# A change to a kernel

A Trainium2 kernel in raw Bass. Each change is traced through the code before it is run; then its result is given, and at the end why.

## The inputs

The reference program's inputs, by name, type and shape:

~~~text
x: float32 [2, 1024, 256]
ctx_1024: float32 [2, 77, 256]
mask_Bx1xS2_if1: int32 [2, 1, 77]
L0_attn_w_attn: float32 [256, 768]
L0_attn_b_attn: float32 [768]
L0_attn_w_proj: float32 [256, 256]
L0_attn_b_proj: float32 [256]
L0_xattn_Wq: float32 [256, 256]
L0_xattn_bq: float32 [256]
L0_xattn_Wk: float32 [256, 256]
L0_xattn_bk: float32 [256]
L0_xattn_Wv: float32 [256, 256]
L0_xattn_bv: float32 [256]
L0_xattn_Wo: float32 [256, 256]
L0_xattn_bo: float32 [256]
L0_ffn_centroids: float32 [8, 256]
L0_ffn_ln_g: float32 [8, 256]
L0_ffn_ln_b: float32 [8, 256]
L0_ffn_w1: float32 [8, 1024, 256]
L0_ffn_b1: float32 [8, 1024]
L0_ffn_w2: float32 [8, 256, 1024]
L0_ffn_b2: float32 [8, 256]
L1_attn_W_qkv: float32 [256, 3072]
L1_attn_b_qkv: float32 [3072]
L1_attn_W_out: float32 [1024, 256]
L1_attn_b_out: float32 [256]
L1_xattn_w_q: float32 [256, 256]
L1_xattn_b_q: float32 [256]
L1_xattn_w_k: float32 [256, 256]
L1_xattn_b_k: float32 [256]
L1_xattn_w_v: float32 [256, 256]
L1_xattn_b_v: float32 [256]
L1_xattn_w_o: float32 [256, 256]
L1_xattn_b_o: float32 [256]
L1_ffn_ln1_w: float32 [256]
L1_ffn_ln2_w: float32 [256]
L1_ffn_wq: float32 [256, 256]
L1_ffn_wk: float32 [256, 256]
L1_ffn_wv: float32 [256, 256]
L1_ffn_wo: float32 [256, 256]
L1_ffn_gate_w: float32 [8, 256]
L1_ffn_w1: float32 [8, 512, 256]
L1_ffn_w2: float32 [8, 256, 512]
L1_ffn_w3: float32 [8, 512, 256]
~~~

## The kernel

This version passes the check below. Parts that the changes do not touch are left out, as marked.

~~~python
import numpy as np
import concourse.bass as bass
from concourse import mybir
from contextlib import ExitStack
F32 = mybir.dt.float32
BF16 = mybir.dt.bfloat16
I32 = mybir.dt.int32
ALU = mybir.AluOpType
ACT = mybir.ActivationFunctionType
AX = mybir.AxisListType
B, S, D = 2, 1024, 256
T = B * S
P = 128
NT = T // P
KD = D // P
C = 256
NC = T // C
CT = C // P
SC = 77
HEADS = 16
E = 8
R = 256
# ... lines 23 to 25 left out
def two_halves(eng, n, step):
    step((0, 0, 0), None)
    step((1, 1, 0), (0, 0, 0))
    with eng.Fori(0, n // 2 - 1) as i:
        step((2 * i + 2, 0, i + 1), (2 * i + 1, 1, i))
        step((2 * i + 3, 1, i + 1), (2 * i + 2, 0, i + 1))
    step(None, (n - 1, 1, n // 2 - 1))
def two_halves_late(eng, n, step):
    step((0, 0, 0), None)
    for g in range(3):
        step((g + 1, (g + 1) % 2, (g + 1) // 2), (g, g % 2, g // 2))
# ... lines 37 to 42 stand in the diff
    step((1, 1, 0), (0, 0, 0), None)
# ... lines 44 to 59 left out
def wait(eng, sem, value):
    if not isinstance(value, int) or value > 0:
        eng.wait_ge(sem, value)
class Stage:
    def __init__(self, nc, name):
        self.nc, self.name, self.ctx, self.sems = nc, name, ExitStack(), []
# ... lines 66 to 72 left out
    def sb(self, name, shape, dt=F32):
        return self.ctx.enter_context(self.nc.sbuf_tensor(f"{self.name}_{name}", shape, dt))
    def ps(self, name, shape, dt=F32):
        return self.ctx.enter_context(self.nc.psum_tensor(f"{self.name}_{name}", shape, dt))
    def sem(self, name):
        self.sems.append(self.nc.alloc_semaphore(name=f"{self.name}_{name}"))
        return self.sems[-1]
    def block(self):
        return self.nc.Block()
def setup_stage(nc, G, x):
    with Stage(nc, "init") as st:
# ... lines 84 to 86 left out
        with st.block() as block:
# ... lines 88 to 108 left out
            def _(dve):
                dve.wait_ge(shaped, 5)
                dve.tensor_copy(G["identb"][:], G["ident"][:])
# ... lines 112 to 118 stand in the diff
    n_units = len(units)
    n_rot = n_units if rope else 0
# ... lines 121 to 124 left out
    SETS = [list(range(s, min(s + 4, n_units))) for s in range(0, n_units, 4)]
    NS = len(SETS)
    USET = len(SETS[0]) if SETS else 0
# ... lines 128 to 131 left out
    with Stage(nc, tag) as st:
# ... lines 133 to 137 left out
        wfs = st.sb("wf", [P, KD, nf]) if nf else None
        bfs = st.sb("bf", [P, nf // P]) if bf is not None else None
        fsc = st.sb("fscale", [P, KD]) if fscale is not None else None
        wvs = st.sb("wv", [P, KD, v_cols]) if wv is not None else None
        bvs = st.sb("bv", [P, v_cols]) if bv is not None else None
# ... lines 143 to 154 left out
        sd = st.sb("sd", [P, CT, 1])
# ... lines 156 to 161 stand in the diff
        HPG = v_cols // hd if wv is not None else 0
# ... lines 163 to 171 left out
        pu_ready, act_free, dve_free = st.sem("proj_ready"), st.sem("proj_free_act"), st.sem("proj_free_dve")
# ... lines 173 to 176 left out
        loads, first_loads = [], []
# ... lines 178 to 198 left out
        def set_buffer(piece, s):
            c, p, r = piece
            return (p, r) if NS == 1 else (s % 2, c * (NS // 2) + s // 2)
# ... lines 202 to 241 left out
        with st.block() as block:
            @block.sync
            def _(sp):
                for dst, src in first_loads:
                    sp.dma_start(dst, src).then_inc(first_ld, 16)
                def step(front, back):
                    if front and attn:
                        c, p, r = front
                        wait(sp, y_ready, c - 1)
                        if narrow:
                            view = attn[0].rearrange("(k e) o f t -> e k o f t", e=2)
                            for e in range(2):
                                sp.dma_start(ot[p][64 * e:64 * (e + 1), :, :],
                                             view[e, :, bass.ds(r, 1), :, C * p:C * (p + 1)].rearrange(
                                                 "k o f t -> f (k o) t")).then_inc(o_ld[p], 16)
                        else:
                            sp.dma_start(ot[p][:], attn[0][:, bass.ds(c * C, C)].rearrange("(k p) t -> p k t", p=P)
                                         ).then_inc(o_ld[p], 16)
                    if not back:
                        for dst, src in loads:
                            sp.dma_start(dst, src).then_inc(w_ld, 16)
                    elif wide is not None:
                        store_sets(sp, back)
                        store_values(sp, back)
# ... lines 266 to 269 left out
                    sp.wait_ge(first_ld, n_first_loads)
# ... lines 271 to 277 stand in the diff
                        store_sets(pool, back)
                    if middle:
                        store_values(pool, middle)
# ... lines 281 to 345 left out
            def _(act):
                def step(front, back):
# ... lines 348 to 353 left out
                    if back:
# ... lines 355 to 357 left out
                        for s in range(NS):
                            b, uses = set_buffer(back, s)
                            us = SETS[s]
                            if rope:
                                wait(act, rotated, c - 1)
                                for n in range(2 * n_units):
                                    act.wait_ge(pu_ready, c * NU + n + 1)
                                    m = n // 2 + n % 2 * n_units
                                    act.activation((swapped if n % 2 else straight)[p][:, n // 2, :],
                                                   psP[(p * NU + n) % RP][:, 0:C], ACT.Identity, bias=bfs[:, m:m + 1]
                                                   ).then_inc(act_free, 1)
# ... lines 369 to 374 stand in the diff
                                    act.wait_ge(pu_ready, c * NU + u + 1)
                                    slot = (p * NU + u) % RP
                                    bias = bfs[:, u:u + 1] if bf is not None else 0.0
                                    act.activation(fo[b][:, i, :], psP[slot][:, 0:C], ACT.Identity if bf is not None
                                                   else ACT.Copy, bias=bias).then_inc(act_free, 1)
# ... lines 380 to 393 left out
            def _(dve):
# ... lines 395 to 417 left out
                def step(front, middle, back):
# ... lines 419 to 461 left out
                    if back:
# ... lines 463 to 465 left out
                        for s in range(NS):
                            b, uses = set_buffer(back, s)
                            if rope:
                                dve.wait_ge(act_free, (c + 1) * 2 * n_units)
# ... lines 470 to 473 left out
                                dve.tensor_tensor(fo[b][:], straight[p][:], swapped[p][:], ALU.add
# ... lines 475 to 480 stand in the diff
                                dve.wait_ge(act_free, c * n_units + SETS[s][-1] + 1)
                            dve.tensor_copy(parts[b][:, :, 0, :], fo[b][:])
# ... lines 483 to 489 left out
                    if middle and n_rows_units:
                        c, p, r = middle
                        if isinstance(c, int) and c == 0:
                            dve.wait_ge(w_ld, n_loads)
                        if wv is not None:
                            wait(dve, v_out[p], r * 16 * CT)
                        if n_rows_units:
# ... lines 497 to 517 left out
def context_stage(nc, G, tag, ctxT, layers, mask, mask_out):
    W = B * SC
    NL = len(layers)
# ... lines 521 to 525 left out
        parts = [st.sb(f"parts{l}", [P, KD, 3, W], BF16) for l in range(NL)]
# ... lines 527 to 531 left out
        loaded, ready, stored, done = st.sem("loaded"), st.sem("ready"), st.sem("stored"), st.sem("done")
# ... lines 533 to 605 left out
Q_PARTS = (0, 0, 1, 1, 0, 2)
# ... lines 607 to 611 left out
def attention_stage(nc, G, tag, *, q, k, v, o, causal=False, cross=False, mask=None, sums=None):
    H, hd = 4, 16
    n_groups = (HEADS // H) * B
    KT = [(0, SC)] if cross else [(i * P, P) for i in range(S // P)]
    NK = SC if cross else S
    QT = S // P
# ... lines 618 to 622 left out
    NS = len(units1)
# ... lines 624 to 628 left out
    VC = H * (hd + 1)
# ... lines 630 to 637 left out
        qs = [st.sb(f"qs{p}", [P, 2, H, 512], BF16) for p in range(3)]
        ks = [st.sb(f"ks{p}", [P, H, SC] if cross else [P, 2, H, 512], BF16) for p in range(3)]
        vs = [st.sb(f"vs{p}", [P, VT, H, hd + 1]) for p in range(3)]
        pr = [st.sb(f"probs{r}", [P, H, 512]) for r in range(RING)]
        osb = [st.sb(f"osb{p}", [P, S]) for p in range(3)]
# ... lines 643 to 647 left out
            rec = st.sb("rec", [P, S])
        on = [st.sb(f"on{p}", [P, S]) for p in range(3)]
        if sums is not None:
            sm, inv = st.sb("sums", [P, H * S // P]), st.sb("inverses", [P, H * S // P])
# ... lines 652 to 658 left out
        ld = [st.sem(f"loaded{p}") for p in range(3)]
        mld = [[st.sem(f"max_placed{p}{w}") for w in range(n_turns)] for p in range(3)]
        if sums is not None:
            sums_out, sums_in = st.sem("sums_out"), st.sem("sums_in")
            inv_out, inv_in = st.sem("inverses_out"), st.sem("inverses_in")
        ones_set = [st.sem("first_ones_set"), st.sem("other_ones_set")]
# ... lines 665 to 667 left out
        st_ready, ex_done, pv_done = st.sem("cols_ready"), st.sem("exp_done"), st.sem("pv_done")
        o_copied = st.sem("out_copied")
        o_turned, q_done, o_back = st.sem("out_turned"), st.sem("out_q_done"), st.sem("out_turned_back")
        n_st = 1 if cross else H
        rec_done, o_done = st.sem("sums_inverted"), st.sem("out_done")
        stored = [st.sem(f"stored{p}") for p in range(3)]
        n_ld = 2 * len(Q_PARTS) + (mask is not None) + 1
# ... lines 675 to 697 left out
                def exchange(g, p):
                    sp.wait_ge(o_copied, g + 1)
                    sp.dma_start(sums[0, p].rearrange("(h t) -> h t", h=H), osb[p][hd:P:32, :]).then_inc(sums_out, 16)
                    sp.wait_ge(sums_out, 16 * (g + 1))
                    sp.dma_start(sm[:], sums[0, p].rearrange("(p x) -> p x", p=P)).then_inc(sums_in, 16)
                    sp.wait_ge(rec_done, g + 1)
                    sp.dma_start(sums[1, p].rearrange("(p x) -> p x", p=P), inv[:]).then_inc(inv_out, 16)
                    sp.wait_ge(inv_out, 16 * (g + 1))
                    wait(sp, o_done, g)
                    for h in range(H):
                        sp.dma_start(rec[32 * h:32 * h + hd, :], sums[1, p, h * S:(h + 1) * S].partition_broadcast(hd)
                                     ).then_inc(inv_in, 16)
# ... lines 710 to 717 left out
                def step(front, back):
                    first = back and isinstance(back[0], int) and back[0] == 0
                    if n_turns == 2 and back and not first:
                        place(back, 0)
                    if front:
                        g, p, r = front
                        wait(sp, pv_done, (g - 2) * NUG)
                        for dst, src in load(p, g):
                            sp.dma_start(dst, src).then_inc(ld[p], 16)
                        if mask is not None:
                            sp.wait_ge(ones_set[min(p, 1)], 1)
                            sp.dma_start(ks[p][base:base + 1, :, :], mask[bass.ds(g, 1), :, :]).then_inc(ld[p], 16)
                    if back:
                        if n_turns == 1 or first:
                            place(back, 0)
                        if n_turns == 2:
                            place(back, 1)
                        if sums is not None and not first:
                            exchange(back[0] - 1, (back[1] + 2) % 3)
# ... lines 737 to 751 left out
                def step(front, back):
                    if back:
                        g, p, r = back
                        if not cross:
                            pool.wait_ge(inv_in, 16 * H * (g + 1))
                            wait(pool, stored[p], r * n_st * 16)
                            pool.tensor_tensor(on[p][:], osb[p][:], rec[:], ALU.mult).then_inc(o_done, 1)
                        pool.wait_ge(o_done, g + 1)
                        if cross:
                            pool.dma_start(o.rearrange("g o f t -> (g o f) t")[bass.ds(P * g, P)], on[p][:, 0:512]
                                           ).then_inc(stored[p], 16)
                            return
                        for h in range(H):
                            pool.dma_start(o.rearrange("g o f t -> (g o) f t")[bass.ds(2 * g, 2), 16 * h:16 * h + 16]
                                           .rearrange("a f t -> f a t"),
                                           on[p][32 * h:32 * h + 16, :].rearrange("f (a t) -> f a t", a=2)
                                           ).then_inc(stored[p], 16)
# ... lines 769 to 988 left out
                def step(front, back):
                    g = back[0] if back else 0
                    later = not isinstance(g, int) or g > 0
                    if front and cross:
                        maxima(front)
                        if later:
                            divide(g - 1)
                    elif front:
                        maxima(front, g - 1 if later else None)
                    elif cross:
                        divide(g - 1)
                        divide(g)
                    else:
                        invert_sums(g - 1)
                        invert_sums(g)
                in_thirds(dve, n_groups, step)
MAIN_PARTS = ((0, 0), (0, 1), (1, 0))
REST_PARTS = ((2, 0), (0, 2), (1, 1))
def narrow_attention_stage(nc, G, tag, *, q, k, v, o, sums, causal=False):
    H, hd = 4, 16
    NG = (HEADS // H) * B
    QT = S // P
# ... lines 1011 to 1016 left out
    VC = hd + 1
# ... lines 1018 to 1028 left out
    NS = len(steps[0]) + len(steps[1])
# ... lines 1030 to 1037 left out
    NPOS = NS + 2
# ... lines 1039 to 1072 left out
    with Stage(nc, tag) as st:
        qs = [st.sb(f"qs{p}", [P, 2, 2, H // 2, 512], BF16) for p in range(3)]
        ks = [st.sb(f"ks{p}", [P, 2, 2, H // 2, 512], BF16) for p in range(3)]
        vs = [st.sb(f"vs{p}", [P, QT, H, VC]) for p in range(3)]
        pr = [st.sb(f"probs{r}", [P, H, 512]) for r in range(RING)]
        osb = [st.sb(f"osb{p}", [P, S]) for p in range(3)]
        rec = st.sb("rec", [P, S])
        on = [st.sb(f"on{p}", [P, S]) for p in range(3)]
        sm, inv = st.sb("sums", [P, H * S // P]), st.sb("inverses", [P, H * S // P])
# ... lines 1082 to 1085 left out
        psC = [st.ps(f"cols{b}", [P, 512]) for b in range(3)]
        psO = st.ps("out", [P, 512])
# ... lines 1088 to 1094 stand in the diff
        s_ready, s_free = st.sem("rows_ready"), st.sem("rows_free")
        mx_ready, mt_ready, mt_done = st.sem("max_ready"), st.sem("max_turned"), st.sem("max_read")
        st_ready, ex_done, pv_done = st.sem("cols_ready"), st.sem("exp_done"), st.sem("pv_done")
        o_copied, rec_done, o_done = st.sem("out_copied"), st.sem("sums_inverted"), st.sem("out_done")
# ... lines 1099 to 1126 stand in the diff
                    for e in range(2):
                        for i in range(2):
# ... lines 1129 to 1172 stand in the diff
                    pool.wait_ge(o_done, g + 1)
# ... lines 1174 to 1181 left out
            def _(pe):
# ... lines 1183 to 1215 left out
                def run(slot):
                    kind, g, w, j = slot
                    if kind == "turn" and (g, w) == (NG - 1, 1):
                        pe.wait_ge(s_free, NG * NS)
                        turn_max(g, w, psR[0])
                        return
# ... lines 1222 to 1228 stand in the diff
                    else:
                        turn_max(g, w, psR[pos % 2])
                def cols_pair(g, n):
# ... lines 1232 to 1237 stand in the diff
                    dst = [psC[(2 * at + e) % 3] for e in range(2)]
                    def score(e, rows, kind, start, stop):
# ... lines 1240 to 1288 left out
            def _(act):
                def copy_out(g, w):
                    act.wait_ge(pv_done, g * NUG + unit_end[w])
# ... lines 1292 to 1297 stand in the diff
                        at = g * NPER + n
                        for e in range(2):
                            act.wait_ge(st_ready, 2 * at + e + 1)
                            if hp == 0 and e == 0:
                                wait(act, pv_done, g * NUG + ug - RING + 1)
# ... lines 1303 to 1310 left out
            def _(dve):
# ... lines 1312 to 1360 left out
                for g in range(NG):
# ... lines 1362 to 1366 left out
                        run(slot)
# ... lines 1368 to 1374 stand in the diff
    HQ = QT // 2
    scale = float(hd) ** -0.5
# ... lines 1377 to 1380 left out
    with Stage(nc, tag) as st:
        qs = [st.sb(f"qs{p}", [P, S], BF16) for p in range(2)]
        ks = [st.sb(f"ks{p}", [P, S], BF16) for p in range(2)]
        qf = [st.sb(f"qf{p}", [P, S]) for p in range(2)]
        kf = [st.sb(f"kf{p}", [P, S]) for p in range(2)]
        nmx = [st.sb(f"nmx{p}", [P, S], BF16) for p in range(2)]
        vs = [st.sb(f"vs{p}", [P, QT, 2 * (hd + 1)]) for p in range(2)]
        onesb = st.sb("onesb", [P, P], BF16)
        pr = [st.sb(f"probs{r}", [P, 2, 512]) for r in range(RING)]
        part = [[st.sb(f"sums{w}{j}", [P, 2, 512]) for j in range(2)] for w in range(2)]
        lsb = st.sb("lsb", [P, 512])
        sm, inv = st.sb("sm", [P, 2, 8]), st.sb("inv", [P, 8])
        total = st.sb("total", [P, 8])
        rec = st.sb("rec", [P, 512])
        osb = [st.sb(f"osb{w}", [P, 512]) for w in range(2)]
# ... lines 1396 to 1398 left out
        psR = st.ps("rows", [P, 2, 512])
# ... lines 1400 to 1408 stand in the diff
        added, l_ready, l_copied = st.sem("exp_added"), st.sem("sums_ready"), st.sem("sums_copied")
        sums_out, sums_in = st.sem("sums_out"), st.sem("sums_in")
        inv_done, inv_out, rec_in = st.sem("sums_inverted"), st.sem("inverses_out"), st.sem("inverses_in")
        o_copied, o_done = st.sem("out_copied"), st.sem("out_done")
        stored = [st.sem(f"stored{w}") for w in range(2)]
        with st.block() as block:
            @block.sync
            def _(sp):
                def load_qk(front):
                    g, p, r = front
                    feats, cols = bass.ds(r * P, P), slice(p * S, (p + 1) * S)
# ... lines 1420 to 1425 stand in the diff
                    sp.dma_start(vs[p][:].rearrange("p t x -> p (t x)"),
                                 v[bass.ds(r, 1), :, p * QT:(p + 1) * QT, :].rearrange("g p t x -> p (g t x)")
                                 ).then_inc(vld[p], 16)
                def place(piece, w):
                    g, p, r = piece
# ... lines 1431 to 1435 left out
                def sums_to_rows(u, w):
                    sp.wait_ge(l_copied, u + 1)
                    sp.dma_start(sums[0, w], lsb[0:P:32, :]).then_inc(sums_out, 16)
# ... lines 1439 to 1450 left out
                def store(u, w, p, r):
                    sp.wait_ge(o_done, u + 1)
                    sp.dma_start(o[bass.ds(r * P, P), p * S + 512 * w:p * S + 512 * (w + 1)], on[w][:]
# ... lines 1454 to 1462 stand in the diff
                    later = not isinstance(g, int) or g > 0
                    before = (1 - p, r if p else r - 1)
                    for w in range(2):
                        u = 2 * g + w
                        if w == 0 and front:
                            load_qk(front)
                        if later:
                            store(u - 2, w, *before)
                        if w == 0 and front:
                            load_v(front)
                        if later or w:
                            sums_to_rows(u - 1, 1 - w)
# ... lines 1475 to 1480 stand in the diff
                            spread_inverses(u - 1, 1 - w)
                    if not front:
                        store(u - 1, 0, p, r)
                        sums_to_rows(u, 1)
# ... lines 1485 to 1491 stand in the diff
            def _(pool):
                def step(front, back):
                    if not back:
                        return
                    g, p, r = back
                    for w in range(2):
                        u = 2 * g + w
                        for j in range(2):
                            acc = part[w][j]
                            for n in range(3):
                                i = 4 * j + n + 1
                                if n:
                                    pool.drain()
                                elif not isinstance(g, int) or g > 0:
                                    pool.wait_ge(l_ready, u - 1)
# ... lines 1507 to 1513 stand in the diff
                def rows_step(piece, w, j):
                    g, p, r = piece
# ... lines 1516 to 1522 stand in the diff
                        mm = pe.matmul(psR[:, h, :], qs[p][rows, t:t + P], ks[p][rows, a:a + 512], start=True, stop=True)
# ... lines 1524 to 1529 left out
                def cols_unit(back, w, i):
                    g, p, r = back
                    n = (2 * g + w) * QT + i
                    dst = psC[i % 2]
                    if i == 0:
                        pe.wait_ge(mld[p][w], 16 * 4 * (r + 1))
                    if not (isinstance(g, int) and n < 2):
                        pe.wait_ge(ex_done, n - 1)
                    queries = slice(512 * w, 512 * (w + 1))
                    for h in range(2):
                        rows = slice(64 * h, 64 * (h + 1))
# ... lines 1541 to 1568 left out
                def step(front, back):
# ... lines 1570 to 1612 left out
                    if not front:
# ... lines 1614 to 1620 stand in the diff
                    act.wait_ge(pv_done, (u + 1) * QT)
                    wait(act, o_done, u - 1)
                    act.activation(osb[w][:], psO[w][:], ACT.Copy).then_inc(o_copied, 1)
                def copy_sums(u):
                    act.wait_ge(l_ready, u + 1)
                    wait(act, sums_out, 16 * u)
                    act.activation(lsb[:], psR[:, 1, :], ACT.Copy).then_inc(l_copied, 1)
                def step(front, back):
                    if not back:
                        return
                    g, p, r = back
                    later = not isinstance(g, int) or g > 0
                    for w in range(2):
                        u = 2 * g + w
                        for i in range(QT):
                            act.wait_ge(st_ready, u * QT + i + 1)
                            if later or w:
                                act.wait_ge(pv_done, (u - 1) * QT + i + 1)
                                act.wait_ge(added, (u - 1) * NADD + added_at[i])
                            act.activation(pr[i][:], psC[i % 2][:], ACT.Exp, scale=scale).then_inc(ex_done, 1)
                            if i == 1 and (later or w):
                                copy_out(u - 1, 1 - w)
                            if i == 3 and (later or w):
                                copy_sums(u - 1)
# ... lines 1645 to 1651 stand in the diff
                for p in range(2):
# ... lines 1653 to 1663 stand in the diff
                    dve.tensor_reduce(mxw[:, j % 2, :, j // 2:j // 2 + 1], psR[:], AX.X, ALU.max).then_inc(s_free, 1)
                def join_maxima(piece, w):
                    dve.drain()
                    wait(dve, mt_ready, 2 * piece[0] + w)
# ... lines 1668 to 1678 left out
                def invert(u):
# ... lines 1680 to 1683 left out
                    dve.reciprocal(inv[:], total[:]).then_inc(inv_done, 1)
                def normalize(u, w, r):
                    dve.wait_ge(rec_in, 16 * 2 * (u + 1))
                    wait(dve, stored[w], r * 16)
                    dve.wait_ge(o_copied, u + 1)
# ... lines 1689 to 1695 stand in the diff
                        negate_max(front, 0)
# ... lines 1697 to 1701 left out
                    for w in range(2):
                        u = 2 * g + w
                        ahead = back if w == 0 else front
                        if ahead:
                            for j in range(ROWS // 2, ROWS):
                                maximum(ahead, 1 - w, j)
# ... lines 1708 to 1715 stand in the diff
                            for j in range(ROWS // 2):
# ... lines 1717 to 1719 left out
                    if not front:
# ... lines 1721 to 1727 stand in the diff
def route_stage(nc, G, tag, K, rows, sorted_rows, table, place, weight):
    NJ = n_pieces(K)
# ... lines 1730 to 1743 left out
        ex, owner = st.sb("ex", [P, NT]), st.sb("owner", [P, NJ])
        ge = st.sb("ge", [P, NJ])
        zero = st.sb("zero", [P, 2, D])
        psB, psT_ = st.ps("before", [P, KN * E]), st.ps("totals", [P, KN * E])
# ... lines 1748 to 1840 left out
def expert_stage(nc, G, tag, K, sorted_rows, results, table, *, F, w1, w2, w3=None, b1=None, b2=None, g=None, b=None):
    NJ = n_pieces(K)
    NF = F // P
    RT = R // P
# ... lines 1845 to 1856 left out
        gate = st.sb("gated", [P, 2, R])
# ... lines 1858 to 1862 left out
        ld = [st.sem(f"loaded{p}") for p in range(2)]
# ... lines 1864 to 1869 left out
        n_ld = 16 * (3 + RT if affine else 3)
# ... lines 1871 to 1986 left out
def combine_stage(nc, G, tag, K, results, place, weight, add, out=None):
    with Stage(nc, tag) as st:
        got = st.sb("got", [P, K * NT, D])
        fetched, ready, stored = st.sem("fetched"), st.sem("ready"), st.sem("stored")
        X = G["X"]
        with st.block() as block:
# ... lines 1993 to 2013 left out
            def _(sp):
                if out is not None:
                    for t in range(NT):
                        sp.wait_ge(ready, t + 1)
                        sp.dma_start(out[t * P:(t + 1) * P, :], X[:, t, :]).then_inc(stored, 16)
                    sp.wait_ge(stored, 16 * NT)
def decoder(nc, A, out):
    G = {"cos": A["cos"], "sin": A["sin"]}
    Q16 = nc.dram_tensor("q16_scratch", (3, HEADS // 4, 2 * B, 64, 512), BF16, kind="Internal").ap()
# ... lines 2023 to 2028 stand in the diff
    CM = nc.dram_tensor("mask_scratch", (HEADS // 4 * B, 4, SC), BF16, kind="Internal").ap()
    OA = nc.dram_tensor("attn_scratch", (HEADS // 4, 2 * B, 64, 512), F32, kind="Internal").ap()
    SU = nc.dram_tensor("sums_scratch", (2, 3, 4 * S), F32, kind="Internal").ap()
    SW = nc.dram_tensor("sums_wide_scratch", (2, 2, 4, 512), F32, kind="Internal").ap()
    OW = nc.dram_tensor("attn_wide_scratch", (1024, T), F32, kind="Internal").ap()
# ... lines 2034 to 2038 left out
    with Stage(nc, "g") as g:
# ... lines 2040 to 2055 left out
        token_stage(nc, G, "t1", norm="ln", attn=(OA, A["wo0"], A["bo0"]), resid=G["X"], units=units(Q16),
                    wf=A["wq1"], bf=A["bq1"])
        attention_stage(nc, G, "a1", q=Q16, k=CK[0], v=CV[0], o=OA, cross=True, mask=CM)
        token_stage(nc, G, "t2", norm="ln_ln", attn=(OA, A["wo1"], A["bo1"]), resid=G["X"], gate=A["cent"])
        route_stage(nc, G, "r2", 1, G["Z"], SR[0:n_pieces(1) * R, :], table[0], place[0], weight[0])
# ... lines 2061 to 2069 stand in the diff
        token_stage(nc, G, "t5", norm="ln_rms", attn=(OA, A["wo4"], A["bo4"]), resid=G["X"], units=units(Q16, K16),
                    wf=A["wf5"], fscale=A["ln1"], wv=A["wv5"], outs=V16)
# ... lines 2072 to 2083 left out
    hd = D // HEADS
    inv = (np.float32(1.0) / np.float32(10000.0) ** (np.arange(0, hd, 2, dtype=np.float32) / np.float32(hd))
           ).astype(np.float32)
# ... lines 2087 to 2133 left out
~~~

## The check

Each version is built for the chip and then run in the instruction-level simulator with its race detector on. The run must end, and the outputs must be finite and agree with the reference within bounds. A version can fail by a data race, a semaphore race, a deadlock, NaN or inf, wrong values, a read of memory that it has not written, or a refusal by the build. The simulator fills memory that was never written with NaN and refuses most reads of bytes that still belong to an earlier tile.

## Change 1, to the kernel above

~~~diff
--- before.py
+++ after.py
@@ -37,6 +37,16 @@
     with eng.Fori(0, n // 2 - 2) as i:
         step((2 * i + 4, 0, i + 2), (2 * i + 3, 1, i + 1))
         step((2 * i + 5, 1, i + 2), (2 * i + 4, 0, i + 2))
+    step(None, (n - 1, 1, n // 2 - 1))
+def two_halves_peeled(eng, n, step):
+    step((0, 0, 0), None)
+    for g in range(3):
+        step((g + 1, (g + 1) % 2, (g + 1) // 2), (g, g % 2, g // 2))
+    with eng.Fori(0, n // 2 - 3) as i:
+        step((2 * i + 4, 0, i + 2), (2 * i + 3, 1, i + 1))
+        step((2 * i + 5, 1, i + 2), (2 * i + 4, 0, i + 2))
+    for g in range(n - 3, n - 1):
+        step((g + 1, (g + 1) % 2, (g + 1) // 2), (g, g % 2, g // 2))
     step(None, (n - 1, 1, n // 2 - 1))
 def in_stages(eng, n, step):
     step((0, 0, 0), None, None)
@@ -112,7 +122,7 @@
                 dve.tensor_copy(G["maskS"][:], mS[:])
                 dve.tensor_copy(G["maskT"][:], mT[:]).then_inc(done, 1)
 def token_stage(nc, G, tag, *, norm, attn=None, resid=None, units=(), rope=False, wide=None,
-                wf=None, bf=None, fscale=None, wv=None, bv=None, heads_group=4, hd=16, outs=None, gate=None,
+                wf=None, bf=None, fscale=None, wv=None, bv=None, heads_group=4, hd=16, outs=None, gate=None, wide_b=None,
                 ln2=None, x_loaded=None):
     kf = attn[1].shape[0] // P if attn else 0
     narrow = attn is not None and len(attn[0].shape) == 4
@@ -156,6 +166,10 @@
         rs = st.sb("rs", [P, CT, 1])
         if NS:
             fo = [st.sb(f"f{p}", [P, USET, C]) for p in range(2)]
+        if wide_b is not None:
+            fb = [st.sb(f"fb{p}", [P, USET, C], BF16) for p in range(2)]
+            fb_out = [st.sem(f"fb_stored{p}") for p in range(2)]
+            fb_cast = st.sem("fb_cast")
         if NS and wide is None:
             rr = [st.sb(f"r{p}", [P, USET, C]) for p in range(2)]
             parts = [st.sb(f"parts{p}", [P, USET, 3, C], BF16) for p in range(2)]
@@ -271,7 +285,21 @@
                 sp.wait_ge(w_ld, n_loads)
             @block.gpsimd
             def _(pool):
-                if outs is None and not NS or wide is not None:
+                if outs is None and not NS:
+                    return
+                if wide is not None:
+                    def step(front, back):
+                        if not back:
+                            return
+                        c, p, r = back
+                        for s in range(NS):
+                            b, uses = set_buffer(back, s)
+                            pool.wait_ge(fb_cast, c * NS + s + 1)
+                            dst = wide_b[SETS[s][0] * P:(SETS[s][-1] + 1) * P, bass.ds(c * C, C)]
+                            pool.dma_start(dst.rearrange("(i p) t -> p i t", p=P), fb[b][:]).then_inc(fb_out[b], 16)
+                    two_halves(pool, NC, step)
+                    for b in range(2):
+                        pool.wait_ge(fb_out[b], NC * NS // 2 * 16)
                     return
                 def step(front, middle, back):
                     if back:
@@ -369,6 +397,7 @@
                             else:
                                 if wide is not None:
                                     wait(act, f_out[b], uses * store_per_use)
+                                    wait(act, fb_cast, c * NS + s - 1)
                                 else:
                                     wait(act, parts_ready, c - 1)
                                 for i, u in enumerate(us):
@@ -475,6 +504,9 @@
                                                   ).then_inc(rotated, 1)
                                 dve.drain()
                             if wide is not None:
+                                dve.wait_ge(act_free, c * n_units + SETS[s][-1] + 1)
+                                wait(dve, fb_out[b], uses * 16)
+                                dve.tensor_copy(fb[b][:], fo[b][:]).then_inc(fb_cast, 1)
                                 continue
                             wait(dve, f_out[b], uses * store_per_use)
                             if not rope:
@@ -1088,7 +1120,8 @@
         if causal:
             mask = {n: [st.sb(f"{n}{b}", [P, P], BF16) for b in range(2)] for n in ("ident", "maskS", "maskT")}
             masks_set = st.sem("masks_set")
-        ld = [st.sem(f"loaded{p}") for p in range(3)]
+        main_ld = [st.sem(f"main_loaded{p}") for p in range(4)]
+        rest_ld = [st.sem(f"rest_loaded{p}") for p in range(4)]
         mld = [[st.sem(f"max_placed{p}{w}") for w in range(2)] for p in range(3)]
         ones_set = [st.sem("first_ones_set"), st.sem("other_ones_set")]
         out_zeroed = st.sem("out_zeroed")
@@ -1099,28 +1132,41 @@
         sums_out, sums_in = st.sem("sums_out"), st.sem("sums_in")
         inv_out, inv_in = st.sem("inverses_out"), st.sem("inverses_in")
         stored = [st.sem(f"stored{p}") for p in range(3)]
-        def loads(p, g):
-            for s in range(len(MAIN_PARTS)):
+        def scores_loads(g, kind, which):
+            p = g % 3
+            x, t = ((q, qs), (k, ks))[which]
+            for s, parts in enumerate((MAIN_PARTS, REST_PARTS)[kind]):
                 for e in range(2):
                     rows = slice(64 * e + 16 * s, 64 * e + 16 * s + 16)
-                    for kind, parts in enumerate((MAIN_PARTS, REST_PARTS)):
-                        for x, t, part in ((q, qs, parts[s][0]), (k, ks, parts[s][1])):
-                            src = x.rearrange("i g o f t -> i (g o) f t")[part, 2 * g:2 * g + 2]
-                            yield (t[p][rows, kind].rearrange("r a m t -> r (a m) t"),
-                                   src.rearrange("a (m e r) t -> e r (a m) t", e=2, r=16)[e])
-            yield (vs[p][:].rearrange("p (a t) h x -> p a (t h x)", a=2),
-                   v.rearrange("g o p t x -> (g o) p (t x)")[2 * g:2 * g + 2].rearrange("a p x -> p a x"))
-        n_ld = len(list(loads(0, 0)))
+                    src = x.rearrange("i g o f t -> i (g o) f t")[parts[which], 2 * g:2 * g + 2]
+                    yield (t[p][rows, kind].rearrange("r a m t -> r (a m) t"),
+                           src.rearrange("a (m e r) t -> e r (a m) t", e=2, r=16)[e])
+        def values_load(g):
+            return (vs[g % 3][:].rearrange("p (a t) h x -> p a (t h x)", a=2),
+                    v.rearrange("g o p t x -> (g o) p (t x)")[2 * g:2 * g + 2].rearrange("a p x -> p a x"))
+        n_main = 2 * 2 * len(MAIN_PARTS)
+        n_rest = n_main + 1
+        def load_main(eng, g, which):
+            for dst, src in scores_loads(g, 0, which):
+                eng.dma_start(dst, src).then_inc(main_ld[3 if g == 1 else g % 3], 16)
+        def load_rest(eng, g, which):
+            for dst, src in scores_loads(g, 1, which):
+                eng.dma_start(dst, src).then_inc(rest_ld[3 if g == 1 else g % 3], 16)
+            if which == 0:
+                eng.dma_start(*values_load(g)).then_inc(rest_ld[3 if g == 1 else g % 3], 16)
+        def loaded(sems, g, n):
+            return (sems[3], 16 * n) if g == 1 else (sems[g % 3], 16 * n * (g // 3 + (g % 3 != 1)))
         with st.block() as block:
             @block.sync
             def _(sp):
                 def load(g):
-                    p = g % 3
+                    if g == 2:
+                        sp.wait_ge(ones_set[1], 1)
                     wait(sp, pv_done, (g - 2) * NUG)
-                    for n, (dst, src) in enumerate(loads(p, g)):
-                        if n == (n_ld - 1) // 3 * 2 and g < 3:
-                            sp.wait_ge(ones_set[min(p, 1)], 1)
-                        sp.dma_start(dst, src).then_inc(ld[p], 16)
+                    for which in range(2):
+                        load_main(sp, g, which)
+                    for which in range(2):
+                        load_rest(sp, g, which)
                 def place(g, w):
                     p = g % 3
                     sp.wait_ge(mt_done, 2 * g + w + 1)
@@ -1129,44 +1175,47 @@
                             row = 64 * e + MAX_ROW + i
                             sp.dma_start(qs[p][row:row + 1, 0, w].rearrange("p m (t q) -> p (m t) q", q=P),
                                          nparts[w][TR // 2 * e:TR // 2 * (e + 1), i, :]).then_inc(mld[p][w], 16)
-                def exchange(g):
-                    p = g % 3
-                    sp.wait_ge(o_copied, 2 * (g + 1))
-                    sp.dma_start(sums[0, p % 2].rearrange("(h t) -> h t", h=H), osb[p][hd:P:32, :]).then_inc(sums_out, 16)
-                    sp.wait_ge(sums_out, 16 * (g + 1))
-                    sp.dma_start(sm[:], sums[0, p % 2].rearrange("(p x) -> p x", p=P)).then_inc(sums_in, 16)
-                    sp.wait_ge(rec_done, g + 1)
-                    sp.dma_start(sums[1, p % 2].rearrange("(p x) -> p x", p=P), inv[:]).then_inc(inv_out, 16)
-                    sp.wait_ge(inv_out, 16 * (g + 1))
-                    wait(sp, o_done, g)
-                    for h in range(H):
-                        sp.dma_start(rec[32 * h:32 * h + hd, :],
-                                     sums[1, p % 2, h * S:(h + 1) * S].partition_broadcast(hd)).then_inc(inv_in, 16)
-                load(0)
+                load_main(sp, 0, 0)
+                load_rest(sp, 0, 0)
                 place(0, 0)
                 for g in range(NG):
-                    if g + 1 < NG:
-                        load(g + 1)
                     if causal:
                         place(g, 1)
-                    if g:
-                        exchange(g - 1)
+                    if g + 2 < NG:
+                        load(g + 2)
                     if not causal:
                         place(g, 1)
                     if g + 1 < NG:
                         place(g + 1, 0)
-                exchange(NG - 1)
             @block.gpsimd
             def _(pool):
                 for p in (1, 2):
                     for e in range(2):
                         pool.memset(ks[p][64 * e + 32:64 * e + 64, 0], 1.0)
                     pool.drain()
+                pool.sem_inc(ones_set[1], 1)
+                for which in range(2):
+                    load_main(pool, 1, which)
+                for which in range(2):
+                    load_rest(pool, 1, which)
                 pool.memset(rec[:], 0.0)
                 pool.drain()
-                pool.sem_inc(ones_set[1], 1)
+                def exchange(g):
+                    p = g % 3
+                    pool.wait_ge(o_copied, 2 * (g + 1))
+                    pool.dma_start(sums[0, p % 2].rearrange("(h t) -> h t", h=H), osb[p][hd:P:32, :]).then_inc(sums_out, 16)
+                    pool.wait_ge(sums_out, 16 * (g + 1))
+                    pool.dma_start(sm[:], sums[0, p % 2].rearrange("(p x) -> p x", p=P)).then_inc(sums_in, 16)
+                    pool.wait_ge(rec_done, g + 1)
+                    pool.dma_start(sums[1, p % 2].rearrange("(p x) -> p x", p=P), inv[:]).then_inc(inv_out, 16)
+                    pool.wait_ge(inv_out, 16 * (g + 1))
+                    wait(pool, o_done, g)
+                    for h in range(H):
+                        pool.dma_start(rec[32 * h:32 * h + hd, :],
+                                     sums[1, p % 2, h * S:(h + 1) * S].partition_broadcast(hd)).then_inc(inv_in, 16)
                 for g in range(NG):
                     p = g % 3
+                    exchange(g)
                     pool.wait_ge(inv_in, 16 * H * (g + 1))
                     wait(pool, stored[p], g // 3 * H * 16)
                     pool.tensor_tensor(on[p][:], osb[p][:], rec[:], ALU.mult).then_inc(o_done, 1)
@@ -1222,7 +1271,7 @@
                     owner = g if kind == "step" or w == 0 else g + 1
                     pos = stream(owner).index(slot)
                     if pos == 0:
-                        pe.wait_ge(ld[owner % 3], 16 * n_ld * (owner // 3 + 1))
+                        pe.wait_ge(*loaded(main_ld, owner, n_main))
                     buffer_free(owner, pos)
                     if kind == "step":
                         rows_step(g, w, j, psR[pos % 2])
@@ -1232,6 +1281,8 @@
                     ug, hp = periods[n]
                     w, i, c0 = ugs[ug]
                     p, at = g % 3, g * NPER + n
+                    if n == 0:
+                        pe.wait_ge(*loaded(rest_ld, g, n_rest))
                     if n in (0, UNIT0):
                         pe.wait_ge(mld[p][w], 16 * 4 * (g // 3 + 1))
                     diag = causal and i * P >= 512 * w
@@ -1292,6 +1343,9 @@
                     if w == 0:
                         wait(act, o_done, g - 2)
                     act.activation(osb[g % 3][:, 512 * w:512 * (w + 1)], psO[:], ACT.Copy).then_inc(o_copied, 1)
+                act.wait_ge(ones_set[0], 1)
+                load_main(act, 0, 1)
+                load_rest(act, 0, 1)
                 for g in range(NG):
                     for n, (ug, hp) in enumerate(periods):
                         w, i, c0 = ugs[ug]
@@ -1368,7 +1422,7 @@
                     if g and at >= len(slots):
                         invert_sums(g - 1)
                 invert_sums(NG - 1)
-def wide_attention_stage(nc, G, tag, *, q, k, v, o, sums):
+def wide_attention_stage(nc, G, tag, *, q, k, qb, kb, v, o, sums):
     hd = 64
     n_groups = HEADS // 2 * B
     QT = S // P
@@ -1400,9 +1454,10 @@
         psC = [st.ps(f"cols{i}", [P, 2, 512]) for i in range(2)]
         psO = [st.ps(f"out{w}", [P, 512]) for w in range(2)]
         ld = [st.sem(f"loaded{p}") for p in range(2)]
+        rld = [st.sem(f"rows_loaded{p}") for p in range(2)]
         vld = [st.sem(f"values_loaded{p}") for p in range(2)]
         mld = [[st.sem(f"max_placed{p}{w}") for w in range(2)] for p in range(2)]
-        set_up, cast = st.sem("constants_set"), st.sem("cast")
+        set_up = st.sem("constants_set")
         s_ready, s_free = st.sem("rows_ready"), st.sem("rows_free")
         mx_ready, mt_ready, mt_done = st.sem("max_ready"), st.sem("max_turned"), st.sem("max_read")
         st_ready, ex_done, pv_done = st.sem("cols_ready"), st.sem("exp_done"), st.sem("pv_done")
@@ -1420,6 +1475,11 @@
                     wait(sp, st_ready, (g - 1) * 2 * QT)
                     sp.dma_start(kf[p][:], k[feats, cols]).then_inc(ld[p], 16)
                     sp.dma_start(qf[p][:], q[feats, cols]).then_inc(ld[p], 16)
+                def load_rows(front):
+                    g, p, r = front
+                    feats, cols = bass.ds(r * P, P), slice(p * S, (p + 1) * S)
+                    sp.dma_start(qs[p][:], qb[feats, cols]).then_inc(rld[p], 16)
+                    sp.dma_start(ks[p][:], kb[feats, cols]).then_inc(rld[p], 16)
                 def load_v(front):
                     g, p, r = front
                     wait(sp, pv_done, (g - 1) * 2 * QT)
@@ -1454,9 +1514,11 @@
                                  ).then_inc(stored[w], 16)
                 def step(front, back):
                     if not back:
-                        sp.wait_ge(set_up, 1)
+                        load_rows(front)
                         load_qk(front)
                         load_v(front)
+                        load_rows((1, 1, 0))
+                        sp.wait_ge(set_up, 1)
                         place(front, 0)
                         return
                     g, p, r = back
@@ -1475,6 +1537,8 @@
                         if w == 0:
                             place(back, 1)
                         elif front:
+                            if not isinstance(g, int) or g + 2 < n_groups:
+                                load_rows((g + 2, p, r + 1))
                             place(front, 0)
                         if later or w:
                             sums_from_rows(u - 1, 1 - w)
@@ -1485,7 +1549,7 @@
                         sums_from_rows(u, 1)
                         spread_inverses(u, 1)
                         store(u, 1, p, r)
-                two_halves_late(sp, n_groups, step)
+                two_halves_peeled(sp, n_groups, step)
                 for w in range(2):
                     sp.wait_ge(stored[w], 16 * n_groups)
             @block.gpsimd
@@ -1507,7 +1571,7 @@
                                 pool.wait_ge(ex_done, u * QT + i + 1)
                                 pool.tensor_tensor(acc[:], acc[:] if n else pr[i - 1][:], pr[i][:], ALU.add
                                                    ).then_inc(added, 1)
-                two_halves_late(pool, n_groups, step)
+                two_halves_peeled(pool, n_groups, step)
             @block.tensor
             def _(pe):
                 pe.wait_ge(set_up, 1)
@@ -1516,7 +1580,7 @@
                     n = (2 * g + w) * ROWS + j
                     t, a = 512 * w + P * (j // 2), 512 * (j % 2)
                     if w == 0 and j == 0:
-                        pe.wait_ge(cast, g + 1)
+                        pe.wait_ge(rld[p], 16 * 2 * (r + 1))
                     wait(pe, s_free, n)
                     for h in range(2):
                         rows = slice(64 * h, 64 * (h + 1))
@@ -1614,7 +1678,7 @@
                         values_unit(back, 1, QT - 2)
                         values_unit(back, 1, QT - 1)
                         add_sums(u, 1, (u + 1) * ROWS)
-                two_halves_late(pe, n_groups, step)
+                two_halves_peeled(pe, n_groups, step)
             @block.scalar
             def _(act):
                 def copy_out(u, w):
@@ -1645,7 +1709,7 @@
                     if not front:
                         copy_out(u, 1)
                         copy_sums(u)
-                two_halves_late(act, n_groups, step)
+                two_halves_peeled(act, n_groups, step)
             @block.vector
             def _(dve):
                 dve.memset(onesb[:], 1.0)
@@ -1653,11 +1717,6 @@
                     dve.memset(nmx[p][:], 0.0)
                 dve.drain()
                 dve.memset(G["tick"][:], 0.0).then_inc(set_up, 1)
-                def cast_qk(piece):
-                    g, p, r = piece
-                    dve.wait_ge(ld[p], 16 * 2 * (r + 1))
-                    dve.tensor_copy(qs[p][:], qf[p][:])
-                    dve.tensor_copy(ks[p][:], kf[p][:]).then_inc(cast, 1)
                 def maximum(piece, w, j):
                     g, p, r = piece
                     dve.wait_ge(s_ready, (2 * g + w) * ROWS + j + 1)
@@ -1689,7 +1748,6 @@
                     dve.tensor_tensor(on[w][:], osb[w][:], rec[:], ALU.mult).then_inc(o_done, 1)
                 def step(front, back):
                     if not back:
-                        cast_qk(front)
                         for j in range(ROWS):
                             maximum(front, 0, j)
                         join_maxima(front, 0)
@@ -1708,8 +1766,6 @@
                             join_maxima(ahead, 1 - w)
                         if later:
                             normalize(u - 2, w, g - 1)
-                        if w == 0 and front:
-                            cast_qk(front)
                         if ahead:
                             negate_max(ahead, 1 - w)
                         if front:
@@ -1721,7 +1777,7 @@
                         normalize(u - 1, 0, g)
                         invert(u)
                         normalize(u, 1, g)
-                two_halves_late(dve, n_groups, step)
+                two_halves_peeled(dve, n_groups, step)
 def n_pieces(K):
     n = K * T // R + E - 1
     return n + n % 2
@@ -2023,6 +2079,7 @@
     K16 = nc.dram_tensor("k16_scratch", (3, HEADS // 4, 2 * B, 64, 512), BF16, kind="Internal").ap()
     V16 = nc.dram_tensor("v16_scratch", (HEADS // 4, 2 * B, P, 4, 4 * 17), F32, kind="Internal").ap()
     QKW = nc.dram_tensor("qk_wide_scratch", (2048, T), F32, kind="Internal").ap()
+    QKB = nc.dram_tensor("qk_wide_bf16_scratch", (2048, T), BF16, kind="Internal").ap()
     VW = nc.dram_tensor("vw_scratch", (HEADS // 2, P, NT, 2 * 65), F32, kind="Internal").ap()
     CK = [nc.dram_tensor(f"ctx_k_scratch{i}", (3, HEADS // 4, B, 64, SC), BF16, kind="Internal").ap() for i in range(2)]
     CV = [nc.dram_tensor(f"ctx_v_scratch{i}", (HEADS // 4, B, SC, 4 * 17), F32, kind="Internal").ap() for i in range(2)]
@@ -2061,9 +2118,9 @@
         expert_stage(nc, G, "e2", 1, SR, RE, table[0], F=1024, w1=A["w1_2"], w2=A["w2_2"], b1=A["b1_2"], b2=A["b2_2"],
                      g=A["g_2"], b=A["b_2"])
         combine_stage(nc, G, "m2", 1, RE[0:n_pieces(1) * R, :], place[0], weight[0], G["Y"])
-        token_stage(nc, G, "t3", norm="ln", resid=G["X"], units=[{}] * 16, wide=QKW, wf=A["wf3"],
+        token_stage(nc, G, "t3", norm="ln", resid=G["X"], units=[{}] * 16, wide=QKW, wide_b=QKB, wf=A["wf3"],
                     bf=A["bf3"], wv=A["wv3"], bv=A["bv3"], outs=VW, heads_group=2, hd=64)
-        wide_attention_stage(nc, G, "a3", q=QKW[0:1024], k=QKW[1024:2048], v=VW, o=OW, sums=SW)
+        wide_attention_stage(nc, G, "a3", q=QKW[0:1024], k=QKW[1024:2048], qb=QKB[0:1024], kb=QKB[1024:2048], v=VW, o=OW, sums=SW)
         token_stage(nc, G, "t4", norm="ln", attn=(OW, A["wo3"], A["bo3"]), resid=G["X"], units=units(Q16),
                     wf=A["wq4"], bf=A["bq4"])
         attention_stage(nc, G, "a4", q=Q16, k=CK[1], v=CV[1], o=OA, cross=True)
~~~

### Trace

1. Hunks, in order.
   - `two_halves_peeled`: a new driver that peels two late groups.
   - `token_stage` gains `wide_b`, `fb[2]` `[P, USET, C]` BF16, `fb_out[2]` and `fb_cast`. Pool stores `fb`. ACT gets `wait(act, fb_cast, c * NS + s - 1)`. DVE casts `fo[b]` to `fb[b]`.
   - Narrow stage: `ld` is split into `main_ld[4]` and `rest_ld[4]`. Loads are spread over SP, Pool and ACT. `exchange` moves to Pool. PE waits are split.
   - Wide stage: new arguments `qb`, `kb` and new `rld[2]`. `load_rows` fills `qs`/`ks` from DRAM. `cast_qk` and `cast` are removed. The PE row wait becomes `rld`. Five engines use the new driver.
   - `decoder`: new `QKB`, passed to t3 and a3.

2. Driver, n = 16. The head covers fronts 0 to 3. `Fori(0, 5)` gives fronts 4 to 13, the last with back (12,0,6). The tail `range(13, 15)` gives front 14 / back 13 and front 15 / back 14, then `step(None, (15, 1, 7))`. Every group occurs once with p = g % 2 and r = g // 2.

3. Space: `fb` adds 2 × 4 × 256 × 2 = 4096 bytes per partition in t3. No total can be formed, since many tiles are left out. Operands: a DVE copy fp32 to BF16 between SBUF tiles and a Pool DMA with equal dtypes are both legal.

4. t3 indices. There are 16 units, so `SETS` has four lists of four, NS = 4, and NC = 8. `set_buffer` gives b = s % 2 and uses = 2c + s // 2. Set k = 4c + s rewrites the `fo[b]` of set k - 2, so ACT needs k - 1 casts: `c * NS + s - 1` is exact. DVE waits `uses * 16` on `fb_out[b]`, which is exact. The final Pool wait is 8·4/2·16 = 256 on each buffer, matching 16 stores. `QKB` is written by these stores before a3 reads it. The counts are right; the order in which DVE reaches the casts remains.

5. Question: can DVE cast set 0 of chunk 0 before ACT needs it? For chunk 0, ACT's waits on `fb_cast` are -1, 0, 1, 2 for s = 0, 1, 2, 3. `wait` skips values not above zero, so sets 0 and 1 pass. Set 2 (units 8 to 11) needs `fb_cast >= 1`.
   The DVE cast sits under `if back:` in `def step(front, middle, back)`. The three-part driver begins `step((0, 0, 0), None, None)`, then `step((1, 1, 0), (0, 0, 0), None)`. Chunk 0 is therefore `middle` one whole step before it is `back`. The `middle` part is the values evacuation, active because t3 passes `wv`. DVE must finish values of chunk 0 before it enters the step that casts set 0 of chunk 0.

6. What do values of chunk 0 need? ACT waits `pu_ready, c * NU + u + 1` for feature unit u, with slot `(p * NU + u) % RP`. Feature units are thus the first 16 of the chunk, and row units follow from index 16. `psP` slots are PSUM tensors; the Trainium skill's PSUM page gives 8 banks per partition and at most one bank per matmul output. With a bank per projection slot, RP is at most 8. Unit 16 takes the slot of unit 16 - RP, which is 8 or later, and that slot must be emptied by ACT.
   - ACT: stopped before unit 8 at `fb_cast >= 1`.
   - PE: fills at most units 8 to 15 and cannot fill unit 16.
   - DVE: in the step with middle = 0, back = None, stopped on the first row unit.
   - `fb_cast` stays 0, since its only increment is in DVE's next step.
   This is a cycle ACT → DVE → PE → ACT. It does not depend on timing.

7. Could the old waits have had this cycle? In the earlier version wide DVE reached `continue` without an increment, and ACT waited only for `f_out[b]`, which SP's stores raise; `store_sets(sp, back)` is independent of DVE's next step. The non-wide form waits `parts_ready, c - 1`, two chunks back, which fits a DVE that lags one step. Only the new wait asks for a cast of the same chunk. The DVE driver call and the row-unit wait lie in left-out lines; the three-argument signature and the printed start of the driver carry this step.

8. Narrow stage counts. n_main = 12, n_rest = 13. Group 0: SP issues 6 main and ACT 6, so `main_ld[0]` = 192; rest is 7 + 6 = 13. Group 1 uses index 3, from Pool alone. Group 4 is the first on index 1: 4 // 3 + 0 = 1. Group 3 gives 2. SP's `load(3)` waits `pv_done >= NUG`, so `qs[0]`, `ks[0]` and `vs[0]` are free. Are the ones in `ks` placed first? ACT waits `ones_set[0]`, Pool drains before its loads, and SP waits `ones_set[1]` at g = 2. These close. Whether `rows_step` reads only kind 0 is in left-out lines.

9. `exchange` on Pool. Slot `p % 2` is 0 for both g = 2 and g = 3. The write for 3 follows Pool's wait on `inv_in` for 2, and `rec_done` covers the read into `sm`. The `rec` memset is drained before the first DMA into it. SP no longer stands between exchange and placement, so no new wait cycle appears.

10. Wide rows. `load_rows((g + 2, p, r + 1))` rewrites `qs[p]` and `ks[p]` after SP's `place(back, 1)`. Does that cover PE's last row reads of g? The maxima of (g, 1) come after `s_ready`, and placement follows them; the wait inside `place` is left out, but `mt_done` is its evident source. `rld[p]` reaches 32(r + 1), as PE waits. The last load is group 15 at back 13; g = 14 fails `g + 2 < n_groups`.

11. Removed waits. `cast_qk` held `dve.wait_ge(ld[p], 16 * 2 * (r + 1))`, which through `cast` also ordered the DMAs into `qf` and `kf` before PE. PE now waits `rld`, a semaphore of other DMAs. `cols_unit` prints `mld` and `ex_done` waits only. SP issue order does not help: the Trainium skill's DMA page says completion is not FIFO per issuing engine. No printed line now waits on `ld`, so PE's reads of `qf`/`kf` look unordered with the loads: a second fault, in a3, unless a left-out line waits.

12. Ranking. The cycle in t3 is met before a3 starts and holds on every schedule; the `ld` race lies behind it. The forecast is a deadlock in t3, with ACT at `fb_cast >= 1` for set 2 of chunk 0, DVE on the first row unit, and PE without a free slot. The residual doubt is the left-out DVE driver call; if it cast before the values, the `ld` race would come forward.

Verdict before the run: it deadlocks (chance of passing: 8 in 100).

### Result

The version deadlocked.

~~~text
DeadlockException: Deadlock detected!
simulate(): machine quiescent with 44 timeline(s) still parked — deadlock:
  core 0 I-10140: parked on SemWait { wait: SyncWait { sync_type: semaphore, id: 116, ant_name: Some("t3_proj_free_act"), wait_mode: sem_ge_imm, wait_value: Some(12), wait_reg: None }, receive_overhead_ns: 0 }
  core 0 I-10282: parked on SemWait { wait: SyncWait { sync_type: semaphore, id: 103, ant_name: Some("t3_fb_cast"), wait_mode: sem_ge_imm, wait_value: Some(1), wait_reg: None }, receive_overhead_ns: 8 }
  core 0 I-10422: parked on SemWait { wait: SyncWait { sync_type: semaphore, id: 116, ant_name: Some("t3_proj_free_act"), wait_mode: sem_ge_imm, wait_value: Some(9), wait_reg: None }, receive_overhead_ns: 29 }
[cut]
~~~

## Trying a fix

Steps 5 and 6 found it: `t3_fb_cast` at 1 stops ACT before set 2; `t3_proj_free_act` at 9 is likely PE's unit 16 with eight slots, and 12 SP's store. Pool can cast without waiting for values. The patch also mends step 11's missing `ld` wait.

~~~diff
--- before.py
+++ after.py
@@ -295,4 +295,7 @@
                         for s in range(NS):
                             b, uses = set_buffer(back, s)
+                            pool.wait_ge(act_free, c * n_units + SETS[s][-1] + 1)
+                            wait(pool, fb_out[b], uses * 16)
+                            pool.tensor_copy(fb[b][:], fo[b][:]).then_inc(fb_cast, 1)
                             pool.wait_ge(fb_cast, c * NS + s + 1)
                             dst = wide_b[SETS[s][0] * P:(SETS[s][-1] + 1) * P, bass.ds(c * C, C)]
@@ -505,7 +508,4 @@
                                 dve.drain()
                             if wide is not None:
-                                dve.wait_ge(act_free, c * n_units + SETS[s][-1] + 1)
-                                wait(dve, fb_out[b], uses * 16)
-                                dve.tensor_copy(fb[b][:], fo[b][:]).then_inc(fb_cast, 1)
                                 continue
                             wait(dve, f_out[b], uses * store_per_use)
@@ -1597,4 +1597,5 @@
                     dst = psC[i % 2]
                     if i == 0:
+                        pe.wait_ge(ld[p], 16 * 2 * (r + 1))
                         pe.wait_ge(mld[p][w], 16 * 4 * (r + 1))
                     if not (isinstance(g, int) and n < 2):
~~~

Pool's cast waits only for ACT's four units and for its own earlier store, so no path leads back through DVE's values. The existing `fb_cast` wait orders the cast before the DMA. The `ld` wait counts both loads of a group; the next increments follow its scores. No space is added. The remaining risks are a Pool cast that the build refuses and a further fault in the narrow stages or in left-out lines. Chance of passing: 80 in 100.

The patched version passed the check.

The run confirms that the cycle is gone; the patched version was not run on a chip. It cures the fault, but gives up DVE as the casting engine. DVE's `middle` step, before the values, is likely another place. "no path leads back through DVE's values" holds for the same chunk only: later feature units follow earlier values on DVE. The value 9 alone does not show unit 16 or eight slots: with `RP` slots, PE would stop for it at unit 8 + `RP`. The `ld` hunk was not tested alone.

## Why change 1 failed

The rule comes from the code: a wait cannot be fed by a step that follows work depending on what the waiter does only after that wait. Before the change SP's stores alone released `fo` to ACT in the wide form. A chip would hang too: these are real semaphore waits, and the Trainium skill's page on debugging hangs lists unsatisfiable waits as a cause.

The trace in hindsight. The forecast was right. Steps 5 and 6 decided it, down to the wait value 1 and the stop before unit 8.

Step 6 rested on left-out lines for the PE slot wait and for DVE standing on the first row unit; the printed part of the message names no `pu_ready` wait. Step 7's reliance on the left-out DVE driver call fits the pass of the patched version, in which the cast no longer stands in a DVE step. Step 10 guessed `mt_done` as the source of the wide `place` wait; the pass fits some such order but does not show its source.

Step 11's second fault, PE reading `qf` and `kf` without a wait on `ld`, was not run by itself. The patched version adds `pe.wait_ge(ld[p], 16 * 2 * (r + 1))` in the same try, so its pass does not show whether a left-out line already waited.

To carry over. When a new buffer's release is produced inside a software-pipelined step, check in which step each engine handles that chunk, and that the producer needs nothing which the waiting engine must do after its wait. When a cast that held a load wait is removed, look for the remaining readers of that load.
